# A change to a kernel

A Trainium2 kernel in raw Bass. Each change is traced through the code before it is run; then its result is given, and at the end why.

## The inputs

The reference program's inputs, by name, type and shape:

~~~text
L0_attn_a_x: float32 [2, 1024, 128]
L0_attn_a_time_maa_x: float32 [1, 1, 128]
L0_attn_a_time_maa_w: float32 [1, 1, 128]
L0_attn_a_time_maa_k: float32 [1, 1, 128]
L0_attn_a_time_maa_v: float32 [1, 1, 128]
L0_attn_a_time_maa_r: float32 [1, 1, 128]
L0_attn_a_maa_w1: float32 [128, 128]
L0_attn_a_maa_w2: float32 [4, 32, 128]
L0_attn_a_decay_w1: float32 [128, 64]
L0_attn_a_decay_w2: float32 [64, 128]
L0_attn_a_time_decay: float32 [1, 1, 128]
L0_attn_a_time_faaaa: float32 [1, 16, 1, 1, 8]
L0_attn_a_Wr: float32 [128, 128]
L0_attn_a_Wk: float32 [128, 128]
L0_attn_a_Wv: float32 [128, 128]
L0_attn_a_Wo: float32 [128, 128]
L0_attn_a_ln_g: float32 [128]
L0_attn_a_ln_b: float32 [128]
L0_attn_b_w_qkv: float32 [3072, 128]
L0_attn_b_w_out: float32 [128, 1024]
L0_attn_b_b_out: float32 [128]
L0_ffn_gate_w: float32 [128, 32]
L0_ffn_shared_gate_w: float32 [128, 256]
L0_ffn_shared_up_w: float32 [128, 256]
L0_ffn_shared_down_w: float32 [256, 128]
L0_ffn_routed_gate_w: float32 [32, 128, 256]
L0_ffn_routed_up_w: float32 [32, 128, 256]
L0_ffn_routed_down_w: float32 [32, 256, 128]
~~~

## The kernel

This version passes the check below. Parts that the changes do not touch are left out, as marked.

~~~python
from contextlib import ExitStack
import concourse.bass as bass
from concourse import mybir
F32 = mybir.dt.float32
BF16 = mybir.dt.bfloat16
I32 = mybir.dt.int32
U32 = mybir.dt.uint32
ALU = mybir.AluOpType
ACT = mybir.ActivationFunctionType
AX = mybir.AxisListType.X
P = 128
C = 128
BATCH = 2
SEQ = 1024
TOK = BATCH * SEQ
TILES = TOK // P
CHUNK = 512
CT = CHUNK // P
STEPS = TOK // CHUNK
HALVES = SEQ // CHUNK
EPS = 1e-5
ARENA = 24000
CREDIT = 1
HEADS_A = 16
N_A = C // HEADS_A
DECAY = 64
MIX = 32
HEADS_B = 16
D_B = 64
PAIRS = HEADS_B * D_B // P
LEVELS = 5
COARSE = sum(TOK // 2 ** (l + 1) for l in range(1, LEVELS + 1))
OCT = 1024
SUB = OCT // P
EXPERTS = 32
INNER = 256
WROW = 2 * INNER + INNER // P * C
SLOTS = 48
assert SLOTS >= TOK // P + EXPERTS - 1 and SLOTS % 4 == 0
CONST = {}
_at = 0
for _n, _w in [("ident", P), ("head_ones", P), ("later", P), ("expert_rank", EXPERTS),
               ("tile_reset", EXPERTS * TILES), ("slot_no", SLOTS), ("tile_start", TILES),
               ("mask_causal", 32), ("mask_block", 32), ("half", TILES), ("pick", N_A * P)]:
    CONST[_n] = (_at, _w)
    _at += _w
CONST_COLS = _at
class Chain:
    def __init__(self, eng, sem):
        self.eng, self.sem, self.n, self.moving = eng, sem, 0, 0
    def __call__(self, ins):
        ins.then_inc(self.sem, 1)
        self.n += 1
        self.eng.wait_ge(self.sem, self.moving + self.n)
    def enter(self, i, per):
        self.moving, self.start, self.per = i * per, self.n, per
    def leave(self, times):
        assert self.n - self.start == self.per, (self.n - self.start, self.per)
        self.moving, self.n = 0, self.start + self.per * times
def hybrid_block(nc, w, out):
    with ExitStack() as ctx:
        def sb(name, shape, dt=F32):
            return ctx.enter_context(nc.sbuf_tensor(name, shape, dt))
        def sem(name):
            return ctx.enter_context(nc.semaphore(name))
        psum = ctx.enter_context(nc.psum_tensor("psum", [P, 8 * 512], F32))
        bank = [psum[:, i * 512:i * 512 + 512] for i in range(8)]
# ... lines 68 to 80 left out
        def carve(n):
            at = used[0]
            used[0] += n
            assert used[0] <= ARENA, used[0]
            return arena[:, at:at + n]
        def constant(name):
            at, width = CONST[name]
            return const[:, at:at + width]
        ident = constant("ident")
        (maa_x, maa_w, maa_k, maa_v, maa_r, t_decay, faaaa, ln_g, ln_b) = (vectors[:, i:i + 1] for i in range(9))
        sorted_x = nc.dram_tensor("sorted_x", (SLOTS * P, C), F32, kind="Internal").ap()
        sorted_y = nc.dram_tensor("sorted_y", (SLOTS * P, C), F32, kind="Internal").ap()
# ... lines 93 to 97 left out
        def tiles_of(ap):
            return ap.rearrange("p (a b) -> p a b", b=C)
        def over(col):
            return col.unsqueeze(2).to_broadcast([P, CT, C])
        mean, var, rstd = (stat[:, CT * i:CT * i + CT] for i in range(3))
        def norm_first(dve, chain, src, centred, square):
            chain(dve.reduce_sum(mean, src, AX))
            chain(dve.scalar_tensor_tensor(tiles_of(centred), over(mean), -1.0 / C, src, ALU.mult, ALU.add))
            chain(dve.tensor_tensor(square, centred, centred, ALU.mult))
            chain(dve.reduce_sum(var, tiles_of(square), AX))
            dve.tensor_scalar(var, var, 1.0 / C, EPS, ALU.mult, ALU.add).then_inc(ln_var, 1)
        def norm_last(dve, centred, target, n):
            dve.wait_ge(ln_rstd, n + 1)
            return dve.tensor_tensor(tiles_of(target), tiles_of(centred), over(rstd), ALU.mult)
        def norm(dve, chain, src, centred, square, target, n, free):
            norm_first(dve, chain, src, centred, square)
            free()
            return norm_last(dve, centred, target, n)
        def norm_power(pool, n):
            pool.wait_ge(ln_var, n + 1)
            pool.tensor_tensor(rstd, var, constant("half")[:, 0:CT], ALU.pow).then_inc(ln_rstd, 1)
# ... lines 119 to 142 left out
        XT_BANK, MISC, FRONT, ROWED, YB, OB = bank[0], bank[1], bank[2:4], bank[4:6], bank[6], bank[7]
        credited = [s[n] for n in "diag kv xf tf o y_done yn_t yn_copied rkv g diag_in state xs d added".split()]
        def a_pe(pe):
            pe.wait_ge(s["weights"], 1)
            pe.wait_ge(loaded, LOADS * 16)
            pe.matmul(MISC[:, 0:1], constant("head_ones"), t_decay, start=True, stop=True).then_inc(s["decay_in"], 1)
            def turn_x(g, half):
                pe.wait_ge(s["xn"], 2 * (g - half) + half + 1)
                if half == 0:
                    pe.wait_ge(s["yn_copied"], g + CREDIT)
                else:
                    pe.wait_ge(s["xs"], g + CREDIT)
                for t in range(CT):
                    i = pe.transpose(XT_BANK[:, t * P:t * P + P], a_norm[2][:, t * C:t * C + C], ident)
                i.then_inc(s["xt"], 1)
            def mix_in(g, half):
                pe.wait_ge(s["xxx"], g + 1)
                pe.wait_ge(s["d"], g + CREDIT)
                pe.matmul(MISC[:, :], w1, a_xxx, start=True, stop=True).then_inc(s["mix_in"], 1)
            def mix_out(g, half, f):
                if f == 0:
                    pe.wait_ge(s["mix"], g + 1)
                if f < 2:
                    pe.wait_ge(s["rkv"], 3 * g + CREDIT)
                else:
                    pe.wait_ge(s["tf"], 4 * g + f - 1 + CREDIT)
                pe.matmul(FRONT[f % 2][:, :], w2[f * MIX:f * MIX + MIX, :], a_mix[f * MIX:f * MIX + MIX, :],
                          start=True, stop=True).then_inc(s["wf"], 1)
            def decay_hidden(g, half):
                pe.wait_ge(s["xf"], 4 * g + 1 + CREDIT)
                pe.matmul(MISC[0:DECAY, :], dw1, a_in[half][0], start=True, stop=True).then_inc(s["decay_in"], 1)
            def project(g, half, n):
                pe.wait_ge(s["xf"], 4 * g + n + 2 + CREDIT)
                if n == 0:
                    pe.wait_ge(s["tf"], 4 * g + 4 + CREDIT)
                if n == 2:
                    pe.wait_ge(s["rkv"], 3 * g + 1 + CREDIT)
                at = (1, 2, 0)[n]
                pe.matmul(FRONT[n % 2][:, :], wrkvo[:, at * C:at * C + C], a_in[half][n + 1],
                          start=True, stop=True).then_inc(s["proj"], 1)
            def decay_out(g, half):
                pe.wait_ge(s["th"], g + 1)
                pe.matmul(MISC[:, :], dw2_mean[0:DECAY, :], a_th[0:DECAY, :], start=True, stop=True)\
                  .then_inc(s["dlog"], 1)
# ... lines 187 to 203 left out
            def turn_y(g, half):
                pe.wait_ge(s["y"], g + 1)
                if half == 0:
                    pe.wait_ge(s["xs"], g + 2 + CREDIT)
                else:
                    pe.wait_ge(s["yn_copied"], g + CREDIT)
                for t in range(CT):
                    i = pe.transpose(XT_BANK[:, t * P:t * P + P], a_y[:, t * P:t * P + P], ident)
                i.then_inc(s["yt"], 1)
            def turn_back(g, half):
                pe.wait_ge(s["xn"], 2 * (g - half) + half + 3)
                for t in range(CT):
                    i = pe.transpose(XT_BANK[:, t * P:t * P + P], a_norm[2][:, t * C:t * C + C], ident)
                i.then_inc(s["yn_t"], 1)
            def project_y(g, half):
                pe.wait_ge(s["yn_copied"], g + 1 + CREDIT)
                pe.wait_ge(s["diag"], 2 - half + g + CREDIT)
                pe.wait_ge(s["added"], g + CREDIT)
                for t in range(CT):
                    i = pe.matmul(OB[:, t * C:t * C + C], a_ynt[:, t * P:t * P + P], wrkvo[:, 3 * C:4 * C],
                                  start=True, stop=True)
                i.then_inc(s["o"], 1)
# ... lines 226 to 266 left out
            def copy_x(g, half):
                act.wait_ge(s["xt"], g + 1)
                act.wait_ge(s["xf"], 4 * (g - half) + CREDIT)
                if half:
                    act.wait_ge(s["xs"], g + CREDIT)
                    act.activation(a_x[1][:, 0:1], a_x[0][:, CHUNK:CHUNK + 1], ACT.Copy)
                act.activation(a_x[half][:, 1:CHUNK + 1], XT_BANK[:, :], ACT.Copy).then_inc(s["xs"], 1)
            def mix(g, half):
                act.wait_ge(s["mix_in"], g + 1)
                act.activation(a_mix, MISC[:, :], ACT.Tanh).then_inc(s["mix"], 1)
# ... lines 277 to 285 left out
            def copy_diagonal(g, half):
                act.wait_ge(s["diag_in"], g + 1 + CREDIT)
                act.activation(a_diag, OB[:, :], ACT.Copy).then_inc(s["diag"], 1)
            def copy_y(g, half):
                act.wait_ge(s["yn_t"], g + 1 + CREDIT)
                act.wait_ge(s["o"], g + CREDIT)
                act.activation(a_ynt, XT_BANK[:, :], ACT.Identity, scale=ln_g, bias=ln_b)\
                   .then_inc(s["yn_copied"], 1)
# ... lines 294 to 308 left out
            def add_x(g, half, f):
                pool.wait_ge(s["tf"], 4 * g + f + 1 + CREDIT)
                x = a_in[half][f]
                pool.tensor_tensor(x, x, a_x[half][:, 1:CHUNK + 1], ALU.add).then_inc(s["xf"], 1)
# ... lines 313 to 354 left out
            def norm_x(g, half):
                def free():
                    if half == 0:
                        dve.wait_ge(s["yn_t"], g + CREDIT)
                    else:
                        dve.wait_ge(s["xt"], g)
                norm(dve, chain, tiles_of(x_tok[:, bass.ds(g * CHUNK, CHUNK)]), a_norm[0], a_norm[1], a_norm[2],
                     2 * (g - half) + half, free).then_inc(s["xn"], 1)
            def shift(g, half):
                dve.wait_ge(s["xs"], g + 1 + CREDIT)
                x = a_x[half][:, 1:CHUNK + 1]
                chain(dve.tensor_tensor(a_xx, a_x[half][:, 0:CHUNK], x, ALU.subtract))
                dve.scalar_tensor_tensor(a_xxx, a_xx, maa_x, x, ALU.mult, ALU.add).then_inc(s["xxx"], 1)
            def mix(g, half, f):
                dve.wait_ge(s["wf"], 4 * g + f + 1)
                dve.scalar_tensor_tensor(a_in[half][f], FRONT[f % 2][:, :], (maa_w, maa_k, maa_v, maa_r)[f], a_xx,
                                         ALU.add, ALU.mult).then_inc(s["tf"], 1)
            def first_states(g, half):
                dve.wait_ge(s["g"], N_A * g + CREDIT)
                if half == 0:
                    chain(dve.memset(a_state[:, :, 0], 0.0))
                else:
                    chain(dve.tensor_copy(a_state[:, :, 0], a_state[:, :, CHUNK]))
# ... lines 378 to 397 left out
            def outputs(g, half):
                dve.wait_ge(s["y_done"], N_A * g + N_A + CREDIT)
                dve.wait_ge(s["dv"], g + 1)
                dve.tensor_tensor(a_y, YB[:, :], a_diag, ALU.add).then_inc(s["y"], 1)
            def norm_y_first(g, half):
                dve.wait_ge(s["yt"], g + 1)
                norm_first(dve, chain, tiles_of(XT_BANK[:, :]), a_norm[0], a_norm[1])
            def norm_y_last(g, half):
                if half == 0:
                    dve.wait_ge(s["xt"], g + 2)
                else:
                    dve.wait_ge(s["yn_t"], g + CREDIT)
                norm_last(dve, a_norm[0], a_norm[2], 2 * (g - half) + half + 2).then_inc(s["xn"], 1)
            def add_output(g, half):
                dve.wait_ge(s["o"], g + 1 + CREDIT)
                chunk = x_tok[:, bass.ds(g * CHUNK, CHUNK)]
                dve.tensor_tensor(chunk, chunk, OB[:, :], ALU.add).then_inc(s["added"], 1)
# ... lines 415 to 469 left out
        LN_F, LN_B = [2 * STEPS, 4 * STEPS], 3 * STEPS
# ... lines 471 to 481 left out
            def step(c, stages):
                for stage, d in stages:
                    if not isinstance(c, int) or c + d >= 0:
                        stage(c + d)
# ... lines 486 to 496 left out
            def turn(c):
                g = c + STEPS * k
                pe.wait_ge(t["xn"], g + 1)
                pe.wait_ge(t["xt_copied"], g + CREDIT)
                for i in range(CT):
                    mm = pe.transpose(bank[0][:, i * P:i * P + P], f_norm[2][:, i * C:i * C + C], ident)
                mm.then_inc(t["xt"], 1)
# ... lines 504 to 512 left out
            def shared_in(c):
                g = c + STEPS * k
                pe.wait_ge(t["h"], 2 * g + CREDIT)
                for n in (0, 2, 1, 3):
                    pe.matmul(bank[2 + n][:, :], shared_up[:, n * P:n * P + P], f_xt_all[:, bass.ds(c * CHUNK, CHUNK)],
                              start=True, stop=True).then_inc(t["shared"], 1)
# ... lines 519 to 539 left out
            def find(stage):
                def load(s, j):
                    expert_at[stage] = pe.value_load(f_slot_at[0:1, bass.ds(s, 1)], min_val=0,
                                                     max_val=(EXPERTS - 1) * WROW)
                return load
            def turn_in(s, j):
                n = SLOTS * k + s
                pe.wait_ge(slot_in[j], 16 * (SLOTS // 4 * k + 1) + 4 * (s - j))
                pe.wait_ge(t["gxt"], n - 1 + CREDIT)
                pe.transpose(bank[j % 2][:, 0:P], f_gx[j], ident).then_inc(t["gx_t"], 1)
            def gate_up(s, j):
                n = SLOTS * k + s
                w_up = experts[:, bass.ds(expert_at["up"], 2 * INNER)]
                pe.wait_ge(t["gxt"], n + 1 + CREDIT)
                pe.wait_ge(t["sh"], n - 1 + CREDIT)
                pe.matmul(bank[2 + j % 2][:, :], f_gxt[j % 2], w_up, start=True, stop=True)\
                  .then_inc(t["gu"], 1)
            def turn_h(s, j):
                n = SLOTS * k + s
                pe.wait_ge(t["sh"], n + 1 + CREDIT)
                pe.wait_ge(t["sht"], n - 1 + CREDIT)
                for half in range(2):
                    mm = pe.transpose(bank[4 + j % 2][:, half * P:half * P + P], f_sh[j % 2][:, half * P:half * P + P], ident)
                mm.then_inc(t["sh_t"], 1)
# ... lines 564 to 574 left out
        def slots(eng, stages):
            lead = max(d for _, d in stages)
            lag = min(d for _, d in stages)
            first, last = 4, SLOTS - 4
            def step(s, j):
                for stage, d in stages:
                    if isinstance(s, int) and not 0 <= s + d < SLOTS:
                        continue
                    stage(s + d, (j + d) % 4)
            for s in range(-lead, first):
                step(s, s % 4)
            with eng.Fori(first // 4, last // 4) as i:
                for j in range(4):
                    step(i * 4 + j, j)
            for s in range(last, SLOTS - lag):
                step(s, s % 4)
        def f_act(act, k):
            def copy_x(c):
                g = c + STEPS * k
                act.wait_ge(t["xt"], g + 1 + CREDIT)
                if not isinstance(g, int) or g > 0:
                    act.wait_ge(t["logits"], g)
                act.activation(f_xt, bank[0][:, :], ACT.Copy)
                act.activation(f_xt_all[:, bass.ds(c * CHUNK, CHUNK)], bank[0][:, :], ACT.Copy).then_inc(t["xt_copied"], 1)
            def gate_shared(c):
                g = c + STEPS * k
                for n in range(2):
                    act.wait_ge(t["shared"], 4 * g + 2 * n + 1)
                    act.wait_ge(t["h"], 2 * g + CREDIT)
                    act.activation(f_gated[n], bank[2 + n][:, :], ACT.Silu).then_inc(t["gated"], 1)
# ... lines 605 to 608 left out
            def copy_in(s, j):
                n = SLOTS * k + s
                act.wait_ge(t["gx_t"], n + 1 + CREDIT)
                act.wait_ge(t["gu"], n - 1 + CREDIT)
                act.activation(f_gxt[j % 2], bank[j % 2][:, 0:P], ACT.Copy).then_inc(t["gxt"], 1)
            def gate(s, j):
                n = SLOTS * k + s
                act.wait_ge(t["gu"], n + 1 + CREDIT)
                act.wait_ge(t["sh"], n - 1 + CREDIT)
                act.activation(f_sg[j % 2], bank[2 + j % 2][:, 0:INNER], ACT.Silu).then_inc(t["sg"], 1)
            def copy_y(s, j):
                n = SLOTS * k + s
                act.wait_ge(t["y"], STEPS * (k + 1) + n + 1 + CREDIT)
                act.wait_ge(slot_out[j], 16 * (SLOTS // 4) * k + 4 * (s - j) + CREDIT)
                act.activation(f_gy[j], bank[6 + j % 2][:, 0:C], ACT.Copy).then_inc(t["y_copied"], 1)
            slots(act, [(copy_in, 1), (gate, 0), (copy_y, -2)])
        def f_dve(dve, chain, k):
            def norm_chunk(c):
                g = c + STEPS * k
                def free():
                    dve.wait_ge(t["xt"], g + CREDIT)
                    dve.wait_ge(t["xs"], g + CREDIT)
                chunk = x_tok[:, bass.ds(c * CHUNK, CHUNK)]
                norm(dve, chain, tiles_of(chunk), f_norm[0], f_norm[1], f_norm[2], c + LN_F[k], free).then_inc(t["xn"], 1)
            def route(c):
                g = c + STEPS * k
# ... lines 635 to 648 left out
            def product_shared(c):
                g = c + STEPS * k
                dve.wait_ge(t["y"], g + SLOTS * k + CREDIT)
                for n in range(2):
                    dve.wait_ge(t["shared"], 4 * g + 2 * n + 2)
                    dve.wait_ge(t["gated"], 2 * g + n + 1 + CREDIT)
                    dve.tensor_tensor(f_h[n], f_gated[n], bank[4 + n][:, :], ALU.mult).then_inc(t["h"], 1)
            def add_shared(c):
                g = c + STEPS * k
                chunk = x_tok[:, bass.ds(c * CHUNK, CHUNK)]
                dve.wait_ge(t["y"], g + SLOTS * k + 1 + CREDIT)
                dve.tensor_tensor(chunk, chunk, bank[6][:, :], ALU.add).then_inc(t["down"], 1)
# ... lines 661 to 687 left out
            def product(s, j):
                n = SLOTS * k + s
                dve.wait_ge(t["sg"], n + 1 + CREDIT)
                dve.wait_ge(t["sh_t"], n - 1 + CREDIT)
                dve.tensor_tensor(f_sh[j % 2], f_sg[j % 2], bank[2 + j % 2][:, INNER:2 * INNER], ALU.mult)\
                   .then_inc(t["sh"], 1)
            def copy_h(s, j):
                n = SLOTS * k + s
                dve.wait_ge(t["sh_t"], n + 1 + CREDIT)
                dve.wait_ge(t["y"], STEPS * (k + 1) + n - 1 + CREDIT)
                dve.tensor_copy(f_sht[j % 2], bank[4 + j % 2][:, 0:INNER]).then_inc(t["sht"], 1)
            slots(dve, [(copy_h, -1), (product, 0)])
            dve.wait_ge(t["down"], STEPS * (k + 1) + CREDIT)
        def add_experts(dve, k, c):
            dve.wait_ge(gathered[c], 16 * CT * (k + 1))
            part = slice(c * CHUNK, c * CHUNK + CHUNK)
            return dve.tensor_tensor(x_tok[:, part], x_tok[:, part], f_back[:, part], ALU.add)
        def f_pool(pool, k):
            def power(c):
                norm_power(pool, c + LN_F[k])
            def keep_x(c):
                pool.wait_ge(t["xn"], c + STEPS * k + 1)
                pool.tensor_copy(f_xs[:, bass.ds(c * CHUNK, CHUNK)], f_norm[2]).then_inc(t["xs"], 1)
            chunks(pool, [(power, 1), (keep_x, 1)])
            x3 = f_xs.rearrange("p (i c) -> p i c", c=C)
            pool.wait_ge(t["xs"], STEPS * (k + 1) + CREDIT)
            pool.wait_ge(t["scored"], k + 1 + CREDIT)
            pool.tensor_tensor(x3, x3, f_score.unsqueeze(2).to_broadcast([P, TILES, C]), ALU.mult).then_inc(t["scaled"], 1)
            pool.wait_ge(t["scaled"], k + 1)
            pool.wait_ge(t["placed"], k + 1)
# ... lines 718 to 723 left out
        def gather(pool, c):
            for i in range(c * CT, c * CT + CT):
                pool.indirect_dma_start(out=f_back[:, i * C:i * C + C], out_offset=None, in_=sorted_y,
                                        in_offset=bass.IndirectOffsetOnAxis(ap=f_row[:, i:i + 1], axis=0))\
                    .then_inc(gathered[c], 16)
        def f_sp(sp, k):
            sp.wait_ge(scattered, 16 * TILES * (k + 1))
            def fetch(s, j):
                n = SLOTS * k + s
                if not isinstance(n, int) or n >= 4:
                    sp.wait_ge(t["gx_t"], n - 3 + CREDIT)
                sp.dma_start(f_gx[j], sorted_x[bass.ds(s * P, P), :]).then_inc(slot_in[j], 16)
            def store(s, j):
                sp.wait_ge(t["y_copied"], SLOTS * k + s + 1 + CREDIT)
                sp.dma_start(sorted_y[bass.ds(s * P, P), :], f_gy[j]).then_inc(slot_out[j], 16)
            slots(sp, [(fetch, 3), (store, -3)])
        used[0] = 0
        b_x = carve(TOK)
        b_odd, b_even = carve(OCT), carve(OCT)
        b_q, b_k = carve(OCT), carve(OCT)
        b_v = [carve(SUB * 3 * D_B).rearrange("p (i c) -> p i c", c=3 * D_B) for _ in range(2)]
        b_s, b_st = carve(2 * SUB * 32), carve(2 * SUB * 32)
        b_max = carve(2 * SUB)
        b_wide = [carve(2 * SUB * P).rearrange("p (s q) -> p s q", q=P) for _ in range(2)]
        b_yt = carve(TOK)
        pools_at = used[0]
        b_at = carve(TOK)
        b_yc, b_ac = carve(OCT), carve(OCT)
        b_yn = carve(TOK)
        b_w, b_w_next = carve(3 * P), carve(3 * P)
        b_wo = carve(C)
        b_bias = carve(C)
        b_norm = [b_q[:, 0:CHUNK], b_q[:, CHUNK:OCT], b_k[:, 0:CHUNK]]
        b_pool, at = [b_x], pools_at
        for level in range(1, LEVELS + 1):
            b_pool.append(arena[:, at:at + TOK // 2 ** level])
            at += TOK // 2 ** level
        FIRST_OF = [sum(TOK // 2 ** (l + 1) for l in range(1, level)) for level in range(1, LEVELS + 2)]
        h = {n: sem("b_" + n) for n in (
            "xn xt x pooled packed ready w_copied proj q_out s_done masked st expd av y_out a_out summed divided normed o acc").split()}
        w_in, wo_in, bias_in = sem("b_w_in"), sem("b_wo_in"), sem("b_bias_in")
        credited += [h[n] for n in "xt x q_out s_done masked expd av y_out a_out summed divided normed o acc".split()]
        def attention(eng, order, chain=None, per=0):
            lead, lag = max(d for _, d in order), min(d for _, d in order)
            def step(p, k):
                for stage, d in order:
                    u = 3 * p + k + d
                    if isinstance(u, int) and not 0 <= u < 3 * PAIRS:
                        continue
                    stage(p + (k + d) // 3, (k + d) % 3, u, (k + d) % 2)
            for k in range(-lead, 6):
                step(0, k)
            with eng.Fori(1, PAIRS // 2 - 1) as i:
                if chain:
                    chain.enter(i - 1, per)
                for k in range(6):
                    step(2 * i, k)
            if chain:
                chain.leave(PAIRS // 2 - 2)
            for k in range(6 - lag):
                step(PAIRS - 2, k)
        def by_head(name, head):
            rows = slice(0, D_B) if (name == "y") == (head == 0) else slice(D_B, P)
            return psum[rows, (4 + 2 * head) * 512:(6 + 2 * head) * 512]
        def outputs_used(eng, p, o):
            if isinstance(p, int) and p == 0:
                return
            eng.wait_ge(h["normed"], (2 * p + o - 1 if o < 2 else 2 * p) + CREDIT)
        def b_columns(o, odd):
            return b_x[:, o * OCT:o * OCT + OCT] if o < 2 else (b_odd if odd else b_even)
        def b_pe(pe):
            with pe.Fori(0, STEPS) as c:
                pe.wait_ge(h["xn"], c + 1)
                pe.wait_ge(h["x"], c + CREDIT)
                for i in range(CT):
                    mm = pe.transpose(bank[0][:, i * P:i * P + P], b_norm[2][:, i * C:i * C + C], ident)
                mm.then_inc(h["xt"], 1)
            pe.wait_ge(h["x"], STEPS + CREDIT)
            pe.wait_ge(h["packed"], 1)
            pe.wait_ge(h["ready"], 1)
            def project_qk(p, o, u, r):
                if o == 0:
                    pe.wait_ge(h["w_copied"], p + 1)
                if o == 1 and (not isinstance(p, int) or p >= 2):
                    pe.wait_ge(h["acc"], 4 * (p - 1) + CREDIT)
                for n in range(4):
                    if not isinstance(u, int) or u > 0 or n > 0:
                        pe.wait_ge(h["q_out"], 6 * u + n - 1 + CREDIT)
                    pe.matmul(bank[n % 2][:, :], b_w[:, n // 2 * P:n // 2 * P + P],
                              b_columns(o, n < 2)[:, n % 2 * 512:n % 2 * 512 + 512],
                              start=True, stop=True).then_inc(h["proj"], 1)
            def project_v(p, o, u, r):
                for i in range(SUB):
                    if i % 4 == 0:
                        pe.wait_ge(h["q_out"], 6 * u + 3 + i // 4 + CREDIT)
                    if i == 5:
                        pe.wait_ge(h["masked"], u + CREDIT)
                    mm = pe.matmul(bank[i // 4][:, i % 4 * P:i % 4 * P + P], b_columns(o, False)[:, i * P:i * P + P],
                                   b_w[:, 2 * P:3 * P], start=True, stop=True)
                    if i % 4 == 3:
                        mm.then_inc(h["proj"], 1)
            def scores(p, o, u, r):
                for i in range(SUB):
                    for half in range(2):
                        for head in range(2):
                            rows = slice(head * D_B, head * D_B + D_B)
                            tok = slice(i * P + 64 * half, i * P + 64 * half + 64)
                            mm = pe.matmul(bank[2 + head][64 * half:64 * half + 64, i * 64:i * 64 + 64],
                                           b_q[rows, tok], b_k[rows, tok], start=True, stop=True)
                mm.then_inc(h["s_done"], 1)
            def weighted(p, o, u, r):
                pe.wait_ge(h["expd"], u + 1 + CREDIT)
                pe.wait_ge(h["q_out"], 6 * u + 6 + CREDIT)
                pe.wait_ge(h["y_out"], 2 * u + CREDIT)
                pe.wait_ge(h["a_out"], 2 * u + CREDIT)
                for head in range(2):
                    for i in range(SUB):
                        mm = pe.matmul(bank[4 + 2 * head + i // 4][:, i % 4 * P:i % 4 * P + P],
                                       b_v[r][:, i, head * D_B:head * D_B + P], b_wide[r][:, head * SUB + i, :],
                                       start=True, stop=True)
                mm.then_inc(h["av"], 1)
            def project_out(p, o, u, r):
                if o != 2:
                    return
                pe.wait_ge(h["normed"], 2 * p + 2 + CREDIT)
                pe.wait_ge(wo_in, 16 * p + 16)
                last = isinstance(u, int) and u + 4 >= 3 * PAIRS
                pe.wait_ge(h["q_out"], (18 * PAIRS if last else 6 * (u + 4) + 6) + CREDIT)
                for i in range(TILES):
                    if i % 4 == 0 and i >= 8:
                        pe.wait_ge(h["acc"], 4 * p + i // 4 - 1 + CREDIT)
                    mm = pe.matmul(bank[i // 4 % 2][:, i % 4 * C:i % 4 * C + C], b_yn[:, i * P:i * P + P], b_wo,
                                   start=True, stop=True)
                    if i % 4 == 3:
                        mm.then_inc(h["o"], 1)
            attention(pe, [(project_qk, 1), (project_v, 1), (scores, 1), (project_out, -3), (weighted, 0)])
        def b_act(act):
            with act.Fori(0, STEPS) as c:
                act.wait_ge(h["xt"], c + 1 + CREDIT)
                act.activation(b_x[:, bass.ds(c * CHUNK, CHUNK)], bank[0][:, :], ACT.Copy).then_inc(h["x"], 1)
            for level in range(1, LEVELS + 1):
                act.wait_ge(h["pooled"], level)
                n = TOK // 2 ** (level + 1)
                blocks = b_pool[level].rearrange("p (g two i) -> p g two i", two=2, i=16)
                for side, dst, scale in ((0, b_even, 1.0), (1, b_odd, 0.25 ** level)):
                    i = act.activation(dst[:, FIRST_OF[level - 1]:FIRST_OF[level - 1] + n]
                                       .rearrange("p (g i) -> p g i", i=16), blocks[:, :, side, :], ACT.Copy, scale=scale)
            i.then_inc(h["packed"], 1)
            act.wait_ge(h["ready"], 1)
            def copy_weights(p):
                act.wait_ge(w_in, 16 * p + 16)
                act.activation(b_w, b_w_next, ACT.Copy).then_inc(h["w_copied"], 1)
            def copy_bank(u, n):
                act.wait_ge(h["proj"], 6 * u + n + 1)
                dst = (b_q, b_k)[n // 2][:, n % 2 * 512:n % 2 * 512 + 512]
                act.activation(dst, bank[n % 2][:, :], ACT.Copy, scale=(D_B ** -0.5, 1.0)[n // 2]).then_inc(h["q_out"], 1)
            def copy_q(p, o, u, r):
                act.wait_ge(h["s_done"], u + CREDIT)
                for n in range(2):
                    copy_bank(u, n)
            def copy_k(p, o, u, r):
                for n in range(2, 4):
                    copy_bank(u, n)
            def copy_v(p, o, u, r):
                act.wait_ge(h["av"], (max(u - 1, 0) if isinstance(u, int) else u - 1) + CREDIT)
                heads = b_v[r].rearrange("p i (a d) -> p i a d", d=D_B)[:, :, 0:3:2, :]
                for n in range(2):
                    act.wait_ge(h["proj"], 6 * u + 5 + n)
                    act.activation(heads[:, 4 * n:4 * n + 4],
                                   bank[n][:, :].rearrange("p (i a d) -> p i a d", a=2, d=D_B), ACT.Copy)\
                       .then_inc(h["q_out"], 1)
                if o == 2 and not (isinstance(u, int) and u == 3 * PAIRS - 1):
                    copy_weights(p + 1)
            def exponents(p, o, u, r):
                act.wait_ge(h["st"], u + 1)
                act.wait_ge(h["av"], (max(u - 1, 0) if isinstance(u, int) else u - 1) + CREDIT)
                for j in range(4):
                    q = slice(32 * j, 32 * j + 32)
                    i = act.activation(b_wide[r][q, :, q], b_st[q, :].rearrange("p (s q) -> p s q", q=32), ACT.Exp)
                i.then_inc(h["expd"], 1)
            def copy_y(p, o, u, r):
                act.wait_ge(h["av"], u + 1 + CREDIT)
                outputs_used(act, p, o)
                dst = b_yt[:, o * OCT:o * OCT + OCT] if o < 2 else b_yc
                for head in range(2):
                    act.activation(dst[head * D_B:head * D_B + D_B, :], by_head("y", head), ACT.Copy).then_inc(h["y_out"], 1)
            copy_weights(0)
            attention(act, [(copy_q, 1), (copy_k, 1), (copy_y, -1), (exponents, 0), (copy_v, 1)])
        def b_dve(dve, chain):
            for c in range(STEPS):
                chain(add_experts(dve, 0, c))
                norm(dve, chain, tiles_of(x_tok[:, c * CHUNK:c * CHUNK + CHUNK]), *b_norm, c + LN_B,
                     lambda: dve.wait_ge(h["xt"], c + CREDIT)).then_inc(h["xn"], 1)
            dve.wait_ge(h["x"], STEPS + CREDIT)
            chain(dve.memset(b_odd[:, COARSE:OCT], 0.0))
            chain(dve.memset(b_even[:, COARSE:OCT], 0.0))
            for level in range(1, LEVELS + 1):
                two = b_pool[level - 1].rearrange("p (n two) -> p n two", two=2)
                dve.tensor_tensor(b_pool[level], two[:, :, 0], two[:, :, 1], ALU.add).then_inc(h["pooled"], 1)
                dve.wait_ge(h["pooled"], level)
            dve.wait_ge(bias_in, 16)
            x3 = x_tok[:, :].rearrange("p (i c) -> p i c", c=C)
            chain(dve.tensor_tensor(x3, x3, b_bias.unsqueeze(1).to_broadcast([P, TILES, C]), ALU.add))
            dve.wait_ge(h["packed"], 1)
            def soften(p, o, u, r):
                mask = constant("mask_causal" if o < 2 else "mask_block")
                s3 = b_s.rearrange("p (s k) -> p s k", k=32)
                dve.wait_ge(h["s_done"], u + 1 + CREDIT)
                if not isinstance(u, int) or u > 0:
                    dve.wait_ge(h["st"], u)
                for j in range(4):
                    rows = slice(32 * j, 32 * j + 32)
                    blocks = psum[rows, 2 * 512:4 * 512].rearrange("p (s k) -> p s k", k=64)[:, :, j % 2 * 32:j % 2 * 32 + 32]
                    i = dve.tensor_tensor(s3[rows], blocks, mask[rows].unsqueeze(1).to_broadcast([32, 2 * SUB, 32]), ALU.add)
                i.then_inc(h["masked"], 1)
                dve.wait_ge(h["masked"], u + 1 + CREDIT)
                chain(dve.reduce_max(b_max, s3, AX))
                chain(dve.tensor_tensor(s3, s3, b_max.unsqueeze(2).to_broadcast([P, 2 * SUB, 32]), ALU.subtract))
                dve.wait_ge(h["expd"], u + CREDIT)
                dve.transpose(b_st, b_s).then_inc(h["st"], 1)
            def copy_sums(p, o, u, r):
                dve.wait_ge(h["av"], u + 1 + CREDIT)
                outputs_used(dve, p, o)
                dst = b_at[:, o * OCT:o * OCT + OCT] if o < 2 else b_ac
                for head in range(2):
                    if o < 2:
                        i = dve.tensor_scalar(dst[head * D_B:head * D_B + D_B, :], by_head("a", head), 1e-8, None, ALU.add)
                    else:
                        i = dve.tensor_copy(dst[head * D_B:head * D_B + D_B, :], by_head("a", head))
                    i.then_inc(h["a_out"], 1)
            def divide(batch):
                def stage(p, o, u, r):
                    if o == 2:
                        if batch == 0:
                            dve.wait_ge(h["summed"], p + 1 + CREDIT)
                        part = b_at[:, batch * OCT:batch * OCT + OCT]
                        dve.reciprocal(part, part).then_inc(h["divided"], 1)
                return stage
            def gather_out(p, o, u, r):
                if o != 2:
                    return
                for n in range(4):
                    dve.wait_ge(h["o"], 4 * p + n + 1 + CREDIT)
                    part = slice(n * 512, n * 512 + 512)
                    dve.tensor_tensor(x_tok[:, part], x_tok[:, part], bank[n % 2][:, :], ALU.add).then_inc(h["acc"], 1)
            attention(dve, [(divide(0), -1), (divide(1), -2), (soften, 1), (gather_out, -3), (copy_sums, 0)], chain, 6 * 2)
            dve.wait_ge(h["acc"], 4 * PAIRS + CREDIT)
        def b_pool_engine(pool):
            gather(pool, 0)
            for c in range(STEPS):
                if c + 1 < STEPS:
                    gather(pool, c + 1)
                norm_power(pool, c + LN_B)
            for r in range(2):
                pool.memset(b_wide[r], 0.0)
                i = pool.memset(b_v[r][:, :, D_B:2 * D_B], 1.0)
            i.then_inc(h["ready"], 1)
            chain = Chain(pool, pool_chain)
            def join(p, o, u, r):
                if o != 2:
                    return
                for sums in (True, False):
                    pool.wait_ge(h["a_out" if sums else "y_out"], 2 * u + 2 + CREDIT)
                    fine, coarse = (b_at, b_ac) if sums else (b_yt, b_yc)
                    for level in range(1, LEVELS + 1):
                        span = 2 ** level
                        at, count = FIRST_OF[level - 1], TOK // (2 * span)
                        dst = fine.rearrange("p (g c s) -> p g c s", c=32, s=span)[:, :, 16:32, span - 1]
                        i = pool.tensor_tensor(dst, dst, coarse[:, at:at + count].rearrange("p (g c) -> p g c", c=16), ALU.add)
                        if sums and level == LEVELS:
                            i.then_inc(h["summed"], 1)
                        else:
                            chain(i)
            def scale(p, o, u, r):
                if o != 2:
                    return
                pool.wait_ge(h["o"], 4 * p + CREDIT)
                for b in range(BATCH):
                    part = slice(b * OCT, b * OCT + OCT)
                    pool.wait_ge(h["divided"], 2 * p + b + 1 + CREDIT)
                    pool.tensor_tensor(b_yn[:, part], b_yt[:, part], b_at[:, part], ALU.mult).then_inc(h["normed"], 1)
            attention(pool, [(join, 0), (scale, 0)], chain, 2 * (2 * LEVELS - 1))
        def b_sp(sp):
            def weights_in(p):
                sp.dma_start(b_w_next.rearrange("p (n c) -> p n c", c=P), w["w_qkv"][bass.ds(p, 1)].rearrange("a c n j -> (a c) n j"))\
                  .then_inc(w_in, 16)
            def out_weights_in(p):
                sp.dma_start(b_wo, w["w_out"][bass.ds(p, 1)].rearrange("a c j -> (a c) j")).then_inc(wo_in, 16)
            sp.wait_ge(h["xn"], 1)
            sp.dma_start(b_bias, w["b_out"].to_broadcast([P, C])).then_inc(bias_in, 16)
            weights_in(0)
            out_weights_in(0)
            sp.wait_ge(h["w_copied"], 1)
            weights_in(1)
            with sp.Fori(2, PAIRS) as p:
                sp.wait_ge(h["w_copied"], p)
                weights_in(p)
                sp.wait_ge(h["o"], 4 * (p - 1) + CREDIT)
                out_weights_in(p - 1)
            sp.wait_ge(h["o"], 4 * (PAIRS - 1) + CREDIT)
            out_weights_in(PAIRS - 1)
        final = sem("final")
# ... lines 1026 to 1032 left out
        LOADS, LATER_LOADS = len(loads), len(later)
        EXPERT_LOADS = 8
        @block.sync
        def _(sp):
# ... lines 1037 to 1039 left out
            for dst, src in loads:
                sp.dma_start(dst, src).then_inc(loaded, 16)
            for dst, src in later:
                sp.dma_start(dst, src).then_inc(loaded_later, 16)
            for i in range(EXPERT_LOADS):
                part = slice(i * EXPERTS * WROW // EXPERT_LOADS, (i + 1) * EXPERTS * WROW // EXPERT_LOADS)
                sp.dma_start(experts[:, part], w["experts"][:, part]).then_inc(loaded_experts, 16)
            sp.wait_ge(zero_row, 1)
            sp.dma_start(sorted_x.rearrange("(s p) c -> p s c", p=P), zeros[:, :].unsqueeze(1).to_broadcast([P, SLOTS, C]))\
# ... lines 1049 to 1058 left out
        def _(pe):
            a_pe(pe)
            f_pe(pe, 0)
            b_pe(pe)
            f_pe(pe, 1)
        @block.scalar
        def _(act):
            a_act(act)
            f_act(act, 0)
            b_act(act)
            f_act(act, 1)
# ... lines 1070 to 1082 left out
        def _(dve):
            chain = a_dve(dve)
            f_dve(dve, chain, 0)
            b_dve(dve, chain)
            f_dve(dve, chain, 1)
            for c in range(STEPS):
                add_experts(dve, 1, c).then_inc(final, 1)
# ... lines 1090 to 1092 left out
    def put(name, value):
        at, width = CONST[name]
        c[:, at:at + width] = np.broadcast_to(value, (P, width))
# ... lines 1096 to 1112 left out
def kernel(**inputs):
# ... lines 1114 to 1143 left out
    for name, v in laid.items():
        v = np.ascontiguousarray(v)
        arrays["in_" + name] = v
        aps[name] = nc.dram_tensor("in_" + name, v.shape, mybir.dt.from_np(v.dtype), kind="ExternalInput").ap()
    out = nc.dram_tensor("out_0", (TILES, P, C), F32, kind="ExternalOutput").ap()
# ... lines 1149 to 1152 left out
~~~

## The check

Each version is built for the chip and then run in the instruction-level simulator with its race detector on. The run must end, and the outputs must be finite and agree with the reference within bounds. A version can fail by a data race, a semaphore race, a deadlock, NaN or inf, wrong values, a read of memory that it has not written, or a refusal by the build. The simulator fills memory that was never written with NaN and refuses most reads of bytes that still belong to an earlier tile. The race detector takes semaphore waits and drains, with what follows from them, as order. Queue order serves between TensorE's matmuls and transposes, except in the row-tile case below; on another engine it does not order a compute instruction's write after an earlier compute instruction's read, whatever the distance. It also counts as data races, when nothing orders them, two engines on one PSUM bank and 32-partition quadrant, reads included; two matmuls from different row tiles of one tiling mode into one bank and quadrant; and two Pool instructions in which different Q7 cores both read or both write the same 16 partitions, the cores being counted from each operand's start partition. A wait on an engine's compute instruction covers its earlier compute instructions. Most reads of SBUF or PSUM bytes last written under another tensor's name are refused, padding included.

## Change 1, to the kernel above

~~~diff
--- before.py
+++ after.py
@@ -3,6 +3,7 @@
 from concourse import mybir
 F32 = mybir.dt.float32
 BF16 = mybir.dt.bfloat16
+F16 = mybir.dt.float16
 I32 = mybir.dt.int32
 U32 = mybir.dt.uint32
 ALU = mybir.AluOpType
@@ -35,6 +36,7 @@
 EXPERTS = 32
 INNER = 256
 WROW = 2 * INNER + INNER // P * C
+LIFT = 64.0
 SLOTS = 48
 assert SLOTS >= TOK // P + EXPERTS - 1 and SLOTS % 4 == 0
 CONST = {}
@@ -738,8 +740,12 @@
                 sp.dma_start(sorted_y[bass.ds(s * P, P), :], f_gy[j]).then_inc(slot_out[j], 16)
             slots(sp, [(fetch, 3), (store, -3)])
         used[0] = 0
-        b_x = carve(TOK)
-        b_odd, b_even = carve(OCT), carve(OCT)
+        def halves(a):
+            both = a.bitcast(F16)
+            n = both.shape[-1] // 2
+            return both[:, 0:n], both[:, n:2 * n]
+        b_x = halves(carve(TOK))
+        b_coarse = halves(carve(2 * OCT))
         b_q, b_k = carve(OCT), carve(OCT)
         b_v = [carve(SUB * 3 * D_B).rearrange("p (i c) -> p i c", c=3 * D_B) for _ in range(2)]
         b_s, b_st = carve(2 * SUB * 32), carve(2 * SUB * 32)
@@ -750,17 +756,19 @@
         b_at = carve(TOK)
         b_yc, b_ac = carve(OCT), carve(OCT)
         b_yn = carve(TOK)
-        b_w, b_w_next = carve(3 * P), carve(3 * P)
+        b_w, b_w_next = [halves(carve(3 * P)) for _ in range(2)], carve(3 * P)
+        x_full, coarse_full = b_yn, b_yt
+        odd_full, even_full = coarse_full[:, 0:OCT], coarse_full[:, OCT:2 * OCT]
         b_wo = carve(C)
         b_bias = carve(C)
         b_norm = [b_q[:, 0:CHUNK], b_q[:, CHUNK:OCT], b_k[:, 0:CHUNK]]
-        b_pool, at = [b_x], pools_at
+        b_pool, at = [x_full], pools_at
         for level in range(1, LEVELS + 1):
             b_pool.append(arena[:, at:at + TOK // 2 ** level])
             at += TOK // 2 ** level
         FIRST_OF = [sum(TOK // 2 ** (l + 1) for l in range(1, level)) for level in range(1, LEVELS + 2)]
         h = {n: sem("b_" + n) for n in (
-            "xn xt x pooled packed ready w_copied proj q_out s_done masked st expd av y_out a_out summed divided normed o acc").split()}
+            "xn xt x x_low pooled packed high split ready w_high w_split proj q_out s_done masked st expd av y_out a_out summed divided normed o acc").split()}
         w_in, wo_in, bias_in = sem("b_w_in"), sem("b_wo_in"), sem("b_bias_in")
         credited += [h[n] for n in "xt x q_out s_done masked expd av y_out a_out summed divided normed o acc".split()]
         def attention(eng, order, chain=None, per=0):
@@ -789,8 +797,11 @@
             if isinstance(p, int) and p == 0:
                 return
             eng.wait_ge(h["normed"], (2 * p + o - 1 if o < 2 else 2 * p) + CREDIT)
-        def b_columns(o, odd):
-            return b_x[:, o * OCT:o * OCT + OCT] if o < 2 else (b_odd if odd else b_even)
+        PARTS = ((0, 0), (1, 0), (0, 1))
+        def b_columns(o, odd, part):
+            if o < 2:
+                return b_x[part][:, o * OCT:o * OCT + OCT]
+            return b_coarse[part][:, 0:OCT] if odd else b_coarse[part][:, OCT:2 * OCT]
         def b_pe(pe):
             with pe.Fori(0, STEPS) as c:
                 pe.wait_ge(h["xn"], c + 1)
@@ -799,27 +810,33 @@
                     mm = pe.transpose(bank[0][:, i * P:i * P + P], b_norm[2][:, i * C:i * C + C], ident)
                 mm.then_inc(h["xt"], 1)
             pe.wait_ge(h["x"], STEPS + CREDIT)
-            pe.wait_ge(h["packed"], 1)
+            pe.wait_ge(h["x_low"], STEPS)
             pe.wait_ge(h["ready"], 1)
             def project_qk(p, o, u, r):
                 if o == 0:
-                    pe.wait_ge(h["w_copied"], p + 1)
+                    pe.wait_ge(h["w_split"], p + 1)
+                if isinstance(u, int) and u == 2:
+                    pe.wait_ge(h["split"], 1)
                 if o == 1 and (not isinstance(p, int) or p >= 2):
                     pe.wait_ge(h["acc"], 4 * (p - 1) + CREDIT)
                 for n in range(4):
                     if not isinstance(u, int) or u > 0 or n > 0:
                         pe.wait_ge(h["q_out"], 6 * u + n - 1 + CREDIT)
-                    pe.matmul(bank[n % 2][:, :], b_w[:, n // 2 * P:n // 2 * P + P],
-                              b_columns(o, n < 2)[:, n % 2 * 512:n % 2 * 512 + 512],
-                              start=True, stop=True).then_inc(h["proj"], 1)
+                    for i, (a, b) in enumerate(PARTS):
+                        mm = pe.matmul(bank[n % 2][:, :], b_w[(r + o) % 2][a][:, n // 2 * P:n // 2 * P + P],
+                                       b_columns(o, n < 2, b)[:, n % 2 * 512:n % 2 * 512 + 512],
+                                       start=(i == 0), stop=(i == 2))
+                    mm.then_inc(h["proj"], 1)
             def project_v(p, o, u, r):
                 for i in range(SUB):
                     if i % 4 == 0:
                         pe.wait_ge(h["q_out"], 6 * u + 3 + i // 4 + CREDIT)
                     if i == 5:
                         pe.wait_ge(h["masked"], u + CREDIT)
-                    mm = pe.matmul(bank[i // 4][:, i % 4 * P:i % 4 * P + P], b_columns(o, False)[:, i * P:i * P + P],
-                                   b_w[:, 2 * P:3 * P], start=True, stop=True)
+                    for n, (a, b) in enumerate(PARTS):
+                        mm = pe.matmul(bank[i // 4][:, i % 4 * P:i % 4 * P + P],
+                                       b_columns(o, False, b)[:, i * P:i * P + P],
+                                       b_w[(r + o) % 2][a][:, 2 * P:3 * P], start=(n == 0), stop=(n == 2))
                     if i % 4 == 3:
                         mm.then_inc(h["proj"], 1)
             def scores(p, o, u, r):
@@ -860,40 +877,43 @@
         def b_act(act):
             with act.Fori(0, STEPS) as c:
                 act.wait_ge(h["xt"], c + 1 + CREDIT)
-                act.activation(b_x[:, bass.ds(c * CHUNK, CHUNK)], bank[0][:, :], ACT.Copy).then_inc(h["x"], 1)
+                act.activation(x_full[:, bass.ds(c * CHUNK, CHUNK)], bank[0][:, :], ACT.Copy)
+                act.activation(b_x[0][:, bass.ds(c * CHUNK, CHUNK)], bank[0][:, :], ACT.Copy).then_inc(h["x"], 1)
             for level in range(1, LEVELS + 1):
-                act.wait_ge(h["pooled"], level)
+                act.wait_ge(h["pooled"], level + 1)
                 n = TOK // 2 ** (level + 1)
                 blocks = b_pool[level].rearrange("p (g two i) -> p g two i", two=2, i=16)
-                for side, dst, scale in ((0, b_even, 1.0), (1, b_odd, 0.25 ** level)):
+                for side, dst, scale in ((0, even_full, 1.0), (1, odd_full, LIFT * 0.25 ** level)):
                     i = act.activation(dst[:, FIRST_OF[level - 1]:FIRST_OF[level - 1] + n]
                                        .rearrange("p (g i) -> p g i", i=16), blocks[:, :, side, :], ACT.Copy, scale=scale)
             i.then_inc(h["packed"], 1)
+            act.wait_ge(h["packed"], 1)
+            act.activation(b_coarse[0], coarse_full, ACT.Copy).then_inc(h["high"], 1)
             act.wait_ge(h["ready"], 1)
-            def copy_weights(p):
+            def high_weights(p, parity):
                 act.wait_ge(w_in, 16 * p + 16)
-                act.activation(b_w, b_w_next, ACT.Copy).then_inc(h["w_copied"], 1)
-            def copy_bank(u, n):
+                act.activation(b_w[parity][0], b_w_next, ACT.Copy, scale=LIFT).then_inc(h["w_high"], 1)
+            def copy_bank(u, n, scale):
                 act.wait_ge(h["proj"], 6 * u + n + 1)
                 dst = (b_q, b_k)[n // 2][:, n % 2 * 512:n % 2 * 512 + 512]
-                act.activation(dst, bank[n % 2][:, :], ACT.Copy, scale=(D_B ** -0.5, 1.0)[n // 2]).then_inc(h["q_out"], 1)
+                act.activation(dst, bank[n % 2][:, :], ACT.Copy, scale=scale).then_inc(h["q_out"], 1)
             def copy_q(p, o, u, r):
                 act.wait_ge(h["s_done"], u + CREDIT)
                 for n in range(2):
-                    copy_bank(u, n)
+                    copy_bank(u, n, D_B ** -0.5 / (LIFT if o < 2 else LIFT * LIFT))
             def copy_k(p, o, u, r):
                 for n in range(2, 4):
-                    copy_bank(u, n)
+                    copy_bank(u, n, 1 / LIFT)
             def copy_v(p, o, u, r):
                 act.wait_ge(h["av"], (max(u - 1, 0) if isinstance(u, int) else u - 1) + CREDIT)
                 heads = b_v[r].rearrange("p i (a d) -> p i a d", d=D_B)[:, :, 0:3:2, :]
                 for n in range(2):
                     act.wait_ge(h["proj"], 6 * u + 5 + n)
                     act.activation(heads[:, 4 * n:4 * n + 4],
-                                   bank[n][:, :].rearrange("p (i a d) -> p i a d", a=2, d=D_B), ACT.Copy)\
-                       .then_inc(h["q_out"], 1)
-                if o == 2 and not (isinstance(u, int) and u == 3 * PAIRS - 1):
-                    copy_weights(p + 1)
+                                   bank[n][:, :].rearrange("p (i a d) -> p i a d", a=2, d=D_B), ACT.Copy,
+                                   scale=1 / LIFT).then_inc(h["q_out"], 1)
+                if o == 1 and not (isinstance(p, int) and p == PAIRS - 1):
+                    high_weights(p + 1, r)
             def exponents(p, o, u, r):
                 act.wait_ge(h["st"], u + 1)
                 act.wait_ge(h["av"], (max(u - 1, 0) if isinstance(u, int) else u - 1) + CREDIT)
@@ -907,7 +927,8 @@
                 dst = b_yt[:, o * OCT:o * OCT + OCT] if o < 2 else b_yc
                 for head in range(2):
                     act.activation(dst[head * D_B:head * D_B + D_B, :], by_head("y", head), ACT.Copy).then_inc(h["y_out"], 1)
-            copy_weights(0)
+            act.wait_ge(h["split"], 1)
+            high_weights(0, 0)
             attention(act, [(copy_q, 1), (copy_k, 1), (copy_y, -1), (exponents, 0), (copy_v, 1)])
         def b_dve(dve, chain):
             for c in range(STEPS):
@@ -915,16 +936,25 @@
                 norm(dve, chain, tiles_of(x_tok[:, c * CHUNK:c * CHUNK + CHUNK]), *b_norm, c + LN_B,
                      lambda: dve.wait_ge(h["xt"], c + CREDIT)).then_inc(h["xn"], 1)
             dve.wait_ge(h["x"], STEPS + CREDIT)
-            chain(dve.memset(b_odd[:, COARSE:OCT], 0.0))
-            chain(dve.memset(b_even[:, COARSE:OCT], 0.0))
+            chain(dve.memset(odd_full[:, COARSE:OCT], 0.0))
+            dve.memset(even_full[:, COARSE:OCT], 0.0).then_inc(h["pooled"], 1)
             for level in range(1, LEVELS + 1):
                 two = b_pool[level - 1].rearrange("p (n two) -> p n two", two=2)
                 dve.tensor_tensor(b_pool[level], two[:, :, 0], two[:, :, 1], ALU.add).then_inc(h["pooled"], 1)
-                dve.wait_ge(h["pooled"], level)
+                dve.wait_ge(h["pooled"], level + 1)
             dve.wait_ge(bias_in, 16)
             x3 = x_tok[:, :].rearrange("p (i c) -> p i c", c=C)
             chain(dve.tensor_tensor(x3, x3, b_bias.unsqueeze(1).to_broadcast([P, TILES, C]), ALU.add))
-            dve.wait_ge(h["packed"], 1)
+            dve.wait_ge(h["high"], 1)
+            dve.tensor_tensor(b_coarse[1], coarse_full, b_coarse[0], ALU.subtract).then_inc(h["split"], 1)
+            def low_weights(p, parity):
+                dve.wait_ge(h["w_high"], p + 1)
+                dve.scalar_tensor_tensor(b_w[parity][1], b_w_next, LIFT, b_w[parity][0], ALU.mult, ALU.subtract)\
+                   .then_inc(h["w_split"], 1)
+            low_weights(0, 0)
+            def next_weights(p, o, u, r):
+                if o == 1 and not (isinstance(p, int) and p == PAIRS - 1):
+                    low_weights(p + 1, r)
             def soften(p, o, u, r):
                 mask = constant("mask_causal" if o < 2 else "mask_block")
                 s3 = b_s.rearrange("p (s k) -> p s k", k=32)
@@ -966,14 +996,21 @@
                     dve.wait_ge(h["o"], 4 * p + n + 1 + CREDIT)
                     part = slice(n * 512, n * 512 + 512)
                     dve.tensor_tensor(x_tok[:, part], x_tok[:, part], bank[n % 2][:, :], ALU.add).then_inc(h["acc"], 1)
-            attention(dve, [(divide(0), -1), (divide(1), -2), (soften, 1), (gather_out, -3), (copy_sums, 0)], chain, 6 * 2)
+            attention(dve, [(divide(0), -1), (divide(1), -2), (soften, 1), (next_weights, 1), (gather_out, -3), (copy_sums, 0)], chain, 6 * 2)
             dve.wait_ge(h["acc"], 4 * PAIRS + CREDIT)
         def b_pool_engine(pool):
+            def low_x(c):
+                pool.wait_ge(h["x"], c + 1 + CREDIT)
+                part = slice(c * CHUNK, c * CHUNK + CHUNK)
+                pool.tensor_tensor(b_x[1][:, part], x_full[:, part], b_x[0][:, part], ALU.subtract).then_inc(h["x_low"], 1)
             gather(pool, 0)
             for c in range(STEPS):
                 if c + 1 < STEPS:
                     gather(pool, c + 1)
                 norm_power(pool, c + LN_B)
+                if c > 0:
+                    low_x(c - 1)
+            low_x(STEPS - 1)
             for r in range(2):
                 pool.memset(b_wide[r], 0.0)
                 i = pool.memset(b_v[r][:, :, D_B:2 * D_B], 1.0)
@@ -1013,10 +1050,10 @@
             sp.dma_start(b_bias, w["b_out"].to_broadcast([P, C])).then_inc(bias_in, 16)
             weights_in(0)
             out_weights_in(0)
-            sp.wait_ge(h["w_copied"], 1)
+            sp.wait_ge(h["w_split"], 1)
             weights_in(1)
             with sp.Fori(2, PAIRS) as p:
-                sp.wait_ge(h["w_copied"], p)
+                sp.wait_ge(h["w_split"], p)
                 weights_in(p)
                 sp.wait_ge(h["o"], 4 * (p - 1) + CREDIT)
                 out_weights_in(p - 1)
~~~

### Trace

1. Hunks in order.
- `F16` and `LIFT = 64.0` are added.
- `halves` bitcasts an arena slice to fp16 and splits it. `b_x` and `b_coarse` become (high, low) pairs.
- `b_w` becomes two parities of pairs. `x_full` aliases `b_yn`, and `coarse_full` aliases `b_yt`.
- Semaphores `x_low high split w_high w_split` are added and `w_copied` goes.
- PE runs three matmuls per product (`PARTS`), and its waits change.
- ACT writes full and high copies, and its scales change.
- DVE counts `pooled` one higher and adds `b_coarse[1]` and `low_weights`.
- Pool adds `low_x`. SP waits on `w_split`.

2. Space. The f32 columns are: b_x 2048, b_coarse 2048, b_q and b_k 2048, b_v 3072, b_s and b_st 1024, b_max 16, b_wide 4096, b_yt 2048, b_at 2048, b_yc and b_ac 2048, b_yn 2048, b_w 768, b_w_next 384, b_wo 128, b_bias 128. They sum to 23952, under `ARENA = 24000` (95808 of 96000 bytes). `b_x[part]` has 2048 fp16 columns, `b_coarse[part]` 2048 and each `b_w[..][part]` 384, so every slice fits.

3. Does `x_full` collide with the pools? `b_pool[1..5]` take 1024+512+256+128+64 = 1984 columns from `pools_at`, inside `b_at` (2048). `b_yn` lies after `b_ac`. `b_norm` is in `b_q`/`b_k`. No overlap.

4. Loading x. ACT at chunk c writes `x_full`, then `b_x[0]` with the `x` increment; that increment covers both. PE waits `x >= c + CREDIT` before refilling bank 0, so both bank reads are done. Pool `low_x(c)` waits `c + 1 + CREDIT` and raises `x_low`. The uncredited count ends at 4, which PE's `x_low, STEPS` expects. Could Pool's order block? At c=1 Pool serves `norm_power(1)`, then `low_x(0)`, which needs only xt of chunk 0; DVE's norm of chunk 2 later waits for the power of chunk 2. No cycle.

5. Could these early writes hit `f_back`, whose gathers for later chunks are still in flight? `x_full` starts at column 20496, and `b_x[1]` chunk 0 sits at column 1024. The carve of `f_back` is left out, so the printed lines do not settle this; it remains a residual risk.

6. Pooling. COARSE = 512+256+128+64+32 = 992. The memsets cover 992:1024 of both sides, and the second raises `pooled` to 1. Level 1 raises it to 2, and DVE waits `level + 1` = 2; level 5 gives 6. ACT's wait of `level + 1` matches. ACT packs from `b_pool[level]`, waits `packed`, then reads all of `coarse_full`; the memset tails are covered by `pooled >= 2`. DVE waits `high` before subtracting into `b_coarse[1]`. All bytes are written before their reads.

7. Reuse of the aliases. `b_yt` is next written by ACT `copy_y`, and ACT has passed `act.wait_ge(h["split"], 1)`, so both its own read (via `high`) and DVE's read are ordered. `b_yn` is next written by Pool `scale`, after `divided`. DVE's level-1 read precedes that through its `pooled` wait. Pool's own `low_x` read is ordered through PE's wait on `x_low`, then the matmuls, then DVE. `b_at` is written by `copy_sums`; ACT's pool reads end before `high`, which DVE awaited. Closed.

8. Parity. In all three parts of `attention`, r equals u % 2, because the loop uses 6i+k+d and the tail starts at u=18. With u = 3p+o, `(r + o) % 2` = p % 2. At o=1, r = (p+1) % 2, the parity of the next pair. p=0: u=1, r=1 writes b_w[1]. p=3: u=10, r=0 writes b_w[0] for p=4. p=7 is skipped by `PAIRS - 1`. Correct.

9. Overwriting weights. `high_weights(p+1)` comes after ACT's wait `proj >= 6u + 6` for u=3p+1, so PE has finished pair p-1, which used this parity. PE had itself waited `w_split >= p` for that pair, so DVE's read of the old high part is also ordered. DVE writes the low part after `w_high >= p + 2`, hence after the same PE reads. SP overwrites `b_w_next` for pair q only after `w_split >= q`: both readers of pair q-1 are done. Middle trip q=4: w_split 4 means low_weights(3) is finished. Closed.

10. Deadlock, at step 3p where DVE runs `soften(3p+1)`, then `next_weights`. It needs ACT `copy_v(3p+1)`, which needs `av >= 3p` (PE's previous step), project_v (masked 3p+1, from DVE's previous step), and `w_in` for pair p+1. SP first needs `w_split >= p+1` and `o` for pair p-2. `project_out` of that pair is u=3p-4, run at PE step 3p-1. It needs `q_out` 18p+6, from `copy_v(3p)` at ACT step 3p-1, and `acc` from DVE step 3p-1. ACT's `copy_y(3p-1)` at step 3p needs `normed` of pair p-2, whose divides ran by DVE step 3p-2. All come earlier. First trip: p=0 needs SP `weights_in(1)` after `w_split` 1. Last: p=6 loads pair 7, the last SP trip. No cycle.

11. Is the coarse input ready at PE? For u=2, `split >= 1` is waited in the prologue, and later pairs inherit it. The chain count of `6 * 2` still holds, since `next_weights` uses no chain.

12. PSUM. Each group is start, middle, stop, finished before the next group starts. In `project_v` four groups share a bank in sequence. PSUM in the Trainium skill says that `first_mm` clears bits, not data, so completed columns remain and only an open group would suffer; none is open.

13. Values. Products hh + lh + hl drop only low times low, near 2^-22. Weights carry 64, so k and v use 1/64. Odd columns carry another 64, used only for q at o=2, and `copy_q` divides by 64·64 there. Normalised x is at most about sqrt(128)=11.3, and a sum of 32 is about 362, far below fp16 overflow; lifted weights would need entries near 1000 to overflow. `scalar_tensor_tensor` computes 64·w − high, the right residue.

14. Operands. The fp16 outputs all go to SBUF and PSUM stays fp32. Both matmul operands are fp16. Pool's subtract touches SBUF only, starting at partition 0. DVE's two inputs start in the same quadrant. No fp16 reduction is made.

15. Forecast. No fault appears in the printed order. The riskiest new access is the weight double buffer, closed by `act.wait_ge(h["proj"], 6 * u + 5 + n)` before `high_weights(p + 1, r)`. The residual risk is the unseen placement of `f_back` against the earlier writes. A pass is expected.

Verdict before the run: it passes the check (chance of passing: 80 in 100).

### Result

The version passed the check.

## Why change 1 passed

A near version deadlocked:

~~~text
DeadlockException: Deadlock detected!
simulate(): machine quiescent with 53 timeline(s) still parked — deadlock:
  core 0 I-2088: parked on SemWait { wait: SyncWait { sync_type: semaphore, id: 206, ant_name: Some("b_acc"), wait_mode: sem_ge_imm, wait_value: Some(2), wait_reg: None }, receive_overhead_ns: 29 }
  core 0 I-4707: parked on SemWait { wait: SyncWait { sync_type: semaphore, id: 207, ant_name: Some("b_w_in"), wait_mode: sem_ge_imm, wait_value: Some(64), wait_reg: None }, receive_overhead_ns: 8 }
[cut]
~~~

From that version to this one:

~~~diff
--- before.py
+++ after.py
@@ -913,6 +913,6 @@
                                    bank[n][:, :].rearrange("p (i a d) -> p i a d", a=2, d=D_B), ACT.Copy,
                                    scale=1 / LIFT).then_inc(h["q_out"], 1)
-                if o == 0 and not (isinstance(p, int) and p == PAIRS - 1):
-                    high_weights(p + 1, (r + 1) % 2)
+                if o == 1 and not (isinstance(p, int) and p == PAIRS - 1):
+                    high_weights(p + 1, r)
             def exponents(p, o, u, r):
                 act.wait_ge(h["st"], u + 1)
@@ -954,6 +954,6 @@
             low_weights(0, 0)
             def next_weights(p, o, u, r):
-                if o == 0 and not (isinstance(p, int) and p == PAIRS - 1):
-                    low_weights(p + 1, (r + 1) % 2)
+                if o == 1 and not (isinstance(p, int) and p == PAIRS - 1):
+                    low_weights(p + 1, r)
             def soften(p, o, u, r):
                 mask = constant("mask_causal" if o < 2 else "mask_block")
~~~

The tightest place is the wait for the next pair's weights. SP runs `sp.wait_ge(h["o"], 4 * (p - 1) + CREDIT)` in trip p, before `weights_in` of trip p+1. So `weights_in(3)` needs all of pair 0's `project_out`, which PE and DVE run at step 5 (u = 2, d = -3).

The near version loaded at `o == 0`: u = 6 with d = 1, also step 5. ACT's `high_weights(3, ...)` waits for `w_in` 16·3+16 = 64, the printed value. DVE's order puts `next_weights` before `gather_out`, so `low_weights(3, ...)` waits for `w_high` 4 before any `acc`. PE's `project_out` stops at i = 8 on `acc` 4·0+2-1+CREDIT = 2, also printed. SP waits for `o` 5, and the cycle closes. The two printed waits fit exactly; those of DVE and SP are cut, so their part is likely, derived from the code.

In the passing version `if o == 1` moves the load to u = 7, step 6, after `gather_out` of pair 0 at step 5. In general the load for p+1 falls at step 3p and the output it needs at step 3p-1. The deciding rule comes from the code: each engine issues in program order and stops at an unmet wait.

On a chip. No chip run of this version is shown, and a pass in the simulator leaves that open.

The trace in hindsight. The forecast was right. Step 10 decided it: it places the output of pair p-2 at step 3p-1 and the weight load at step 3p, "All come earlier". Recounted at p = 2, these are steps 5 and 6, and the `q_out` figure 18p+6 agrees with 6·(u+4)+6 for u = 3p-4. Step 15 names the weight double buffer as riskiest; the near run shows that the one-step margin of step 10 was also tight. Step 5 rested on left-out lines, the placement of `f_back`; the pass settles that doubt for the simulator only.

To carry over. When a weight load is moved between stages of such a pipeline, follow its DMA back through the loader's earlier waits, and check that the output they need is drained at an earlier step than the new wait, counting stage order within a step.
